# A change to a kernel

A Trainium2 kernel in raw Bass. Each change is traced through the code before it is run; then its result is given, and at the end why.

## The inputs

The reference program's inputs, by name, type and shape:

~~~text
x: float32 [2, 1024, 256]
ctx_1024: float32 [2, 77, 256]
L0_xattn_w_q: float32 [256, 256]
L0_xattn_w_k: float32 [256, 256]
L0_xattn_w_v: float32 [256, 256]
L0_xattn_w_o: float32 [256, 256]
L0_ffn_gate_w: float32 [8, 256]
L0_ffn_w1: float32 [8, 256, 256]
L0_ffn_w2: float32 [8, 256, 256]
L0_ffn_w3: float32 [8, 256, 256]
L0_ffn_sw1: float32 [256, 256]
L0_ffn_sw2: float32 [256, 256]
L0_ffn_sw3: float32 [256, 256]
L0_ffn_expert_bias: float32 [8]
~~~

## The kernel

This version passes the check below. Parts that the changes do not touch are left out, as marked.

~~~python
import numpy as np
import concourse.bass as bass
from concourse import mybir
F32 = mybir.dt.float32
F32R = mybir.dt.float32r
BF16 = mybir.dt.bfloat16
I32 = mybir.dt.int32
U32 = mybir.dt.uint32
ALU = mybir.AluOpType
ACT = mybir.ActivationFunctionType
AXX = mybir.AxisListType.X
P = 128
BATCH, SEQ, DIM = 2, 1024, 256
KEYS, HEADS = 77, 16
HD = DIM // HEADS
TOKENS = BATCH * SEQ
TILES = TOKENS // P
TILES_PER_BATCH = SEQ // P
KT = DIM // P
EXPERTS, TOPK = 8, 2
EPS = 1e-5
BANK = 512
HEADS_PER_BANK = 4
BANK_COLS = HEADS_PER_BANK * KEYS
HALF_COLS = HEADS * KEYS // 2
CHUNKS = -(-HEADS * KEYS // P)
WHOLE_CHUNKS, CHUNK_REST = divmod(HEADS * KEYS, P)
PCOLS = CHUNKS * P
VHEADS = 3
VN = CHUNKS * VHEADS
VW = VHEADS * HD
HV = HD + 1
VALUE_SPLIT = 8
SPLIT_FROM, SPLIT_PARTS = 2, (3, 3, 3, 3, 3, 2, 2, 2, 2, 2, 2)
SCATTERS = {7: (0,), 8: (1,), 9: (2,), 10: (3,), 11: (4,), 12: (5,), 13: (6,), 14: (7,), 15: (8,)}
SHARED_SPLIT = {9: (0,), 10: (1,), 13: (2,), 14: (3,)}
SPLIT_BESIDE = {2: 6, 3: 7, 13: 8, 17: 9, 21: 10, 25: 11, 47: 12, 48: 13, 49: 14, 50: 15}
HOME = (2, 3, 0, 1, 4, 5, 2, 3, 4, 5, 2, 3, 4, 5, 2, 3)
UP = 2 * DIM
EW = KT * UP + KT * DIM
REGION = TOKENS + P
EXPERT, SCORE, ID_EVEN, ID_ODD = DIM, DIM + 2, DIM + 4, DIM + 5
ROW = DIM + 6
ROW_BUFS = 8
LIST_BUFS = 4
RESULTS = TOPK * TOKENS
TILES_B = TOPK * TOKENS // P + EXPERTS - 1
PART = 512
PARTS = (EXPERTS + 1) * EW // PART
PART_ORDER = tuple(range(EXPERTS * EW // PART, PARTS)) + tuple(range(EXPERTS * EW // PART))
SHARED_PARTS = EW // PART
STAGES = 4
PIECE = 256
GROUPS = tuple((t, 2) for t in range(0, TILES, 2))
EARLY = 8
ITEMS = TILES + TILES_B
LAST_EXPERT = EARLY + TILES_B - 1
POOL_SUMS = 6
SUM_GROUPS = ((0, 2), (2, 2), (4, 2), (6, 2), (8, 2), (10, 2), (12, 2))
PSUM_TILES = (14, 15)
READS = SUM_GROUPS + tuple((t, 1) for t in PSUM_TILES)
SUMS_BESIDE = {ITEMS - 4: (0,), ITEMS - 3: (1, 2), ITEMS - 2: (3, 4), ITEMS - 1: (5, 6)}
LOGIT_COL, COUNT_COL = DIM, DIM + 32
RANK_COL, PEAK_COL = DIM, DIM
TABLE_LINKS, ROW_LINK = 18, 16
SPREAD_WITH = 4
PADS_WITH = 3 * STAGES
FAR, NO_EXPERT = float(EXPERTS * REGION + P), 100.0
ROUNDING = float(P << 23)
WARM_UP = 7
TURNED_BANK = (0, 2, 3)
def head_base(c):
    return min(P * c // KEYS, HEADS - VHEADS)
def group_ending(t):
    for g, (first, n) in enumerate(GROUPS):
        if first + n - 1 == t:
            return g
    return None
CHOICE, MASKS, PLACES = 4, 5, 5
def group_of(t):
    return max(g for g, (first, _) in enumerate(GROUPS) if first <= t)
def shared_tile(n):
    if n < EARLY:
        return n
    return n - TILES_B if n > LAST_EXPERT else None
def item_of(t):
    return t if t < EARLY else t + TILES_B
def split_beside(n):
    return SPLIT_BESIDE.get(n)
def need(eng, semaphore, value):
    if value > 0:
        eng.wait_ge(semaphore, value)
def live(t):
    return 0 <= t < TILES
def parts_at(i):
    if not 0 <= i - SPLIT_FROM < len(SPLIT_PARTS):
        return []
    done = sum(SPLIT_PARTS[:i - SPLIT_FROM])
    return list(range(done, done + SPLIT_PARTS[i - SPLIT_FROM]))
def cols(n, width=DIM):
    return bass.ds(n * width, width)
def v3(t, a):
    return t.rearrange("p (a b) -> p a b", a=a)
def tiles_of(tokens):
    return [tokens[b * SEQ:(b + 1) * SEQ, :].rearrange("(p t) d -> p t d", p=P) for b in range(BATCH)]
def rows_of(tokens, t, n):
    u = t % TILES_PER_BATCH
    return tiles_of(tokens)[t // TILES_PER_BATCH][:, u:u + n, :]
def layer_kernel(nc, x, xt, ctxt, wqt, wkt, wvt, wot, gatet, bias, wffn, out):
    def sb(name, n, dt=F32):
        return nc.alloc_sbuf_tensor(name, [P, n], dt)
    lists = nc.dram_tensor("lists", [EXPERTS * REGION + P, ROW], F32, kind="Internal").ap()
    results = nc.dram_tensor("results", [RESULTS + 2 * P, DIM], F32, kind="Internal").ap()
    resid = sb("resid", TILES * DIM)
    value_rows = nc.dram_tensor("value_rows", [BATCH, HEADS * KEYS, HD], F32, kind="Internal").ap()
# ... lines 116 to 132 left out
    w_hi = sb("w_hi", (EXPERTS + 1) * EW, F32R)
# ... lines 134 to 137 left out
    ident = sb("ident", P)
# ... lines 139 to 148 left out
    ids = sb("ids", TILES)
# ... lines 150 to 161 left out
    top8_i = sb("top8_i", 4 * EXPERTS, U32)
    onehot, picked, picked_r = (sb(n, 4 * TOPK * EXPERTS) for n in ("onehot", "picked", "picked_r"))
    chosen, ranks2, dest_f = (sb(n, 4 * TOPK) for n in ("chosen", "ranks2", "dest_f"))
# ... lines 165 to 167 left out
    rounded, padded, end_row = (sb(n, EXPERTS) for n in ("rounded", "padded", "end_row"))
    passed, passed_n = sb("passed", EXPERTS), sb("passed_n", EXPERTS)
    expert_p, before_p, row_f, row_0 = (sb(n, 1) for n in ("expert_p", "before_p", "row_f", "row_0"))
    spare, limit, blocked, region_e = (sb(n, EXPERTS) for n in ("spare", "limit", "blocked", "region_e"))
    limit_p, twice_p = sb("limit_p", 1), sb("twice_p", 1)
    column_i, row_i = sb("column_i", 1, I32), sb("row_i", 1, I32)
    tile_d, dump = sb("tile_d", 2 * TILES_B, BF16), sb("dump", TILES_B + 1)
    x2_hi, x2_lo = sb("x2_hi", 2 * DIM, F32R), sb("x2_lo", 2 * DIM, F32R)
    homes = [[v[:, a:a + DIM] for v in pair] for pair, a in (
# ... lines 177 to 180 left out
    h_hi, h_lo = sb("h_hi", DIM, F32R), sb("h_lo", DIM, F32R)
    v_raw = hid[0:KEYS, 0:BATCH * DIM]
    v_rows = v_rows0[:, :], act_s[:, 0:CHUNKS * HD]
    is_mine, shares = sb("is_mine", TOPK), sb("shares", TOPK)
    share, place = sb("share", TILES_B), sb("place", TILES_B, I32)
    list_rows = probs[:, 0:LIST_BUFS * ROW]
    y_rows = probs_t[:, 0:2 * DIM]
    expert_f, twice, no_place = (probs_t[:, 2 * DIM + n * TILES_B:2 * DIM + (n + 1) * TILES_B] for n in range(3))
    sum_tiles = w_hi[:, 0:TILES * TOPK * DIM].bitcast(F32).rearrange("p (t w) -> p t w", t=TILES)
    psum = nc.alloc_psum_tensor("psum", [P, 8 * BANK], F32)
    bank = [psum[:, n * BANK:(n + 1) * BANK] for n in range(8)]
    o_b, q_b, a_b, r_b = bank[4:8]
    hidden_b, ht_b, y_b = (bank[1], bank[0]), bank[3], bank[2]
    last_y = {PSUM_TILES[0]: bank[4], PSUM_TILES[1]: bank[6]}
    score_view = (psum[:, 0:4 * BANK].rearrange("p (g c) -> p g c", g=4)[:, :, 0:BANK_COLS]
                  .rearrange("p g (h k) -> p g h k", k=KEYS))
    s = {name: nc.alloc_semaphore(name) for name in (
# ... lines 198 to 203 left out
        "t2_ps t2_out gate_ps tanh_g route_step rank_ps rank_read place_step dest_done "
        "scat0 scat1 scat2 scat3 scat4 scat5 scat6 scat7 counts_ps dumps table_step expert_ps pad_out "
        "x2_high x2_low b_in0 b_in1 b_in2 b_in3 b_t_ps b_x_high b_x_low b_h_ps b_silu b_hid b_ht_ps b_h_high b_h_low b_y_ps "
        "b_added b_y b_mine b_share b_meta b_out0 b_out1 last_ps last_out "
        "c_in0 c_in1 c_in2 c_in3 c_in4 c_in5 c_in6 c_in7 c_in8 c_pool c_first c_sum c_out").split()}
    w_in, scat = [s[f"w_in{n}"] for n in range(STAGES)], [s[f"scat{n}"] for n in range(ROW_BUFS)]
    b_in, b_out = [s[f"b_in{n}"] for n in range(LIST_BUFS)], [s["b_out0"], s["b_out1"]]
    c_in = [s[f"c_in{n}"] for n in range(len(READS))]
    links_of = [2 + 2 * n + 6 for _, n in GROUPS]
    links_before = [sum(links_of[:g]) for g in range(len(GROUPS))]
    with nc.Block() as block:
        @block.sync
        def _(sp):
            x_tiles = tiles_of(x)
            resid_tiles = v3(resid[:, :], TILES)
            xt_tiles, turned = xt.rearrange("p (t d) -> p t d", d=DIM), v3(x_t[:, :], TILES)
            sp.dma_start(wk, wkt).then_inc(s["wk_in"], 16)
            sp.dma_start(turned[:, 0:1, :], xt_tiles[:, 0:1, :]).then_inc(s["xt0_in"], 16)
            sp.dma_start(resid_tiles[:, 0:1, :], x_tiles[0][:, 0:1, :]).then_inc(s["x0_in"], 16)
            sp.dma_start(turned[:, 1:3, :], xt_tiles[:, 1:3, :]).then_inc(s["xt1_in"], 16)
            sp.dma_start(resid_tiles[:, 1:3, :], x_tiles[0][:, 1:3, :]).then_inc(s["x1_in"], 16)
            sp.wait_ge(s["v_stored"], 16)
            sp.wait_ge(s["filled"], 17)
            for b in range(BATCH):
                to = v3(v_rows[b], CHUNKS)
                sp.dma_start(to[:, 0:WHOLE_CHUNKS, :], value_rows[b, 0:WHOLE_CHUNKS * P, :]
                             .rearrange("(c p) d -> p c d", p=P)).then_inc(s[f"v_in{b}"], 16)
                sp.dma_start(to[0:CHUNK_REST, WHOLE_CHUNKS, :],
                             value_rows[b, WHOLE_CHUNKS * P:, :]).then_inc(s[f"v_in{b}"], 16)
            sp.dma_start(turned[:, 3:9, :], xt_tiles[:, 3:9, :]).then_inc(s["xt2_in"], 16)
            sp.dma_start(wo[:, :], wot).then_inc(s["wo_in"], 16)
            sp.dma_start(resid_tiles[:, 3:TILES_PER_BATCH, :], x_tiles[0][:, 3:, :]).then_inc(s["x2_in"], 16)
            for n, part in enumerate(PART_ORDER):
                if n == STAGES:
                    sp.dma_start(turned[:, 9:, :], xt_tiles[:, 9:, :]).then_inc(s["xt3_in"], 16)
                    sp.dma_start(resid_tiles[:, TILES_PER_BATCH:, :], x_tiles[1]).then_inc(s["x3_in"], 16)
                if n == PADS_WITH:
                    sp.wait_ge(s["pads_done"], 4)
                    first_rows = lists[0:EXPERTS * REGION, :].rearrange("(e r) c -> r e c", e=EXPERTS)[0:P]
                    sp.dma_start(first_rows, pad_rows[:, :].unsqueeze(1)
                                 .to_broadcast([P, EXPERTS, ROW])).then_inc(s["pad_out"], 16)
                    sp.dma_start(lists[EXPERTS * REGION:, :], pad_rows[:, :]).then_inc(s["pad_out"], 16)
                need(sp, s["split_lo"], (n - STAGES + 1) * (PART // PIECE))
                sp.dma_start(w_stage[:, cols(n % STAGES, PART)],
                             wffn[:, cols(part, PART)]).then_inc(w_in[n % STAGES], 16)
            sp.wait_ge(s["table_step"], ROW_LINK)
            for n in range(ROW_BUFS):
                sp.wait_ge(scat[n], 16 * TOPK * (TILES // ROW_BUFS))
            for j in range(TILES_B):
                row = sp.value_load(row_i[j:j + 1, 0:1], min_val=0, max_val=EXPERTS * REGION)
                need(sp, s["b_t_ps"], j - LIST_BUFS + 1)
                need(sp, s["b_meta"], j - LIST_BUFS + 1)
                sp.dma_start(list_rows[:, cols(j % LIST_BUFS, ROW)],
                             lists[bass.ds(row, P), :]).then_inc(b_in[j % LIST_BUFS], 16)
            for par in range(2):
                sp.wait_ge(b_out[par], 16 * ((TILES_B + 1 - par) // 2))
            token_rows = results[0:RESULTS, :].rearrange("(t k) d -> t (k d)", k=TOPK)
            for n, (t, tiles) in enumerate(READS):
                sp.dma_start(sum_tiles[:, t:t + tiles, :], rows_of(token_rows, t, tiles)).then_inc(c_in[n], 16)
            for n, (t, tiles) in enumerate(SUM_GROUPS):
                sp.wait_ge(s["c_sum"], n + 1)
                sp.dma_start(rows_of(out, t, tiles), resid_tiles[:, t:t + tiles, :]).then_inc(s["c_out"], 16)
            sp.wait_ge(s["c_out"], 16 * len(READS))
        @block.gpsimd
        def _(pool):
            fills = ((ident, 0.0), (head_of, 1.0), (mean_of, 1.0 / DIM), (val_mask, 1.0), (upper, 1.0), (ones, 1.0),
# ... lines 270 to 273 left out
            for t, pitch, n, per_partition in ((iota_e, 1, EXPERTS, 0), (first_row, 0, 1, P)):
                pool.iota(t[:, :], pattern=[[pitch, n]], base=0, channel_multiplier=per_partition,
                          allow_small_or_imprecise_dtypes=True).then_inc(s["filled"], 1)
            pool.iota(ids[:, :], pattern=[[SEQ * TOPK, BATCH], [TOPK, TILES_PER_BATCH]], base=0,
                      channel_multiplier=TILES_PER_BATCH * TOPK,
                      allow_small_or_imprecise_dtypes=True).then_inc(s["filled"], 1)
            pool.iota(region_e[:, :], pattern=[[REGION, EXPERTS]], base=0, channel_multiplier=0,
                      allow_small_or_imprecise_dtypes=True).then_inc(s["filled"], 1)
            pool.wait_ge(s["filled"], 17)
            def cut(t, op, fill, base, pattern, per_partition):
                pool.affine_select(out=t, in_=t, compare_op=op, fill=fill, base=base, pattern=[pattern],
                                   channel_multiplier=per_partition).then_inc(s["masked"], 1)
            cut(ident[:, :], ALU.not_equal, 1.0, 0, [-1, P], 1)
            cut(head_of[:, :], ALU.is_ge, 0.0, 0, [-HD, 2 * HEADS_PER_BANK], 1)
# ... lines 288 to 308 left out
            def query_scale(t):
                pool.wait_ge(s["ln1_step"], 3 * (t + 1))
                pool.tensor_tensor(rstd1[:, t:t + 1], ve1[:, t:t + 1], minus_half[:, :],
                                   ALU.pow).then_inc(s["rstd1_done"], 1)
# ... lines 313 to 356 left out
            for j in range(TILES_B):
                par = j % 2
                pool.wait_ge(s["b_y"], j + 1)
                pool.indirect_dma_start(
                    results, bass.IndirectOffsetOnAxis(ap=place[:, j:j + 1], axis=0),
                    y_rows[:, cols(par)], None).then_inc(b_out[par], 16)
            for g in range(POOL_SUMS):
                t, tiles = SUM_GROUPS[g]
                rows_b = sum_tiles[:, t:t + tiles, :]
                pool.wait_ge(c_in[g], 16)
                pool.wait_ge(s["x2_low"], t + tiles)
                for u in range(tiles):
                    pool.tensor_tensor(x2_t[:, cols(t + u)], rows_b[:, u, 0:DIM], rows_b[:, u, DIM:],
                                       ALU.add).then_inc(s["c_pool"], 1)
        @block.scalar
        def _(act):
            act.dma_start(ctx_t, ctxt).then_inc(s["ctx_in"], 16)
# ... lines 374 to 376 left out
            act.dma_start(bias_b[:, :], bias.partition_broadcast(P)).then_inc(s["bias_in"], 16)
            def copied(to, source, ready, value, done):
                act.wait_ge(s[ready], value)
                act.activation(to, source, ACT.Copy).then_inc(s[done], 1)
# ... lines 381 to 383 left out
            def peaks(i):
                copied(peak_t[:, :], q_b[:, PEAK_COL:PEAK_COL + P], "peak_ps", i + 1, "peak_out")
# ... lines 386 to 392 left out
            def probs_out(i, g):
                n = min(BANK, PCOLS - BANK * g)
                copied(probs_t[:, BANK * g:BANK * g + n], bank[TURNED_BANK[g]][:, 0:n], "pt_ps", 3 * i + g + 1, "pt_out")
            def high_parts(parts):
                for n in parts:
                    act.wait_ge(w_in[n % STAGES], 16 * (n // STAGES + 1))
                    act.activation(w_hi[:, cols(PART_ORDER[n], PART)], w_stage[:, cols(n % STAGES, PART)],
                                   ACT.Copy).then_inc(s["split_hi"], 1)
            def tokens_t(t):
                copied(x2_t[:, cols(t)], r_b[:, 0:DIM], "t2_ps", t + 1, "t2_out")
# ... lines 403 to 409 left out
            def normed_rows(t):
                slot = t % ROW_BUFS
                act.wait_ge(s["rstd2_done"], 2 * t + 2)
                need(act, scat[slot], 16 * TOPK * (t // ROW_BUFS))
                act.activation(rows[:, slot * ROW:slot * ROW + DIM], resid[:, cols(t)], ACT.Identity,
                               scale=rstd2[:, t:t + 1], bias=shift2[:, t:t + 1]).then_inc(s["xn2_done"], 1)
            def shared_high(t):
                act.wait_ge(s["t2_out"], t + 1)
                before = [u for u in range(t) if HOME[u] == HOME[t]]
                if before:
                    act.wait_ge(s["b_h_ps"], item_of(before[-1]) + 1)
                elif HOME[t] >= 2:
                    act.wait_ge(s["s_ps"], TILES_PER_BATCH * (HOME[t] // 2))
                act.activation(shared_hi[t], x2_t[:, cols(t)], ACT.Copy).then_inc(s["x2_high"], 1)
            def x_high(j):
                act.wait_ge(s["b_t_ps"], j + 1)
                act.activation(x2_hi[:, cols(j % 2)], q_b[:, 0:DIM], ACT.Copy).then_inc(s["b_x_high"], 1)
            def silu(n):
                act.wait_ge(s["b_h_ps"], n + 1)
                need(act, s["b_hid"], n)
                gates = hidden_b[n % 2][:, 0:DIM]
                if shared_tile(n) is not None:
                    act.activation(act_s[:, :], gates, ACT.Silu).then_inc(s["b_silu"], 1)
                else:
                    j = n - EARLY
                    act.wait_ge(s["b_meta"], j + 1)
                    act.activation(act_s[:, :], gates, ACT.Silu, scale=share[:, j:j + 1]).then_inc(s["b_silu"], 1)
            def step_b(n):
                copied(h_hi[:, :], ht_b[:, 0:DIM], "b_ht_ps", n + 1, "b_h_high")
                if n + 3 < ITEMS and shared_tile(n + 3) is None:
                    x_high(n + 3 - EARLY)
                if n + 2 < ITEMS:
                    silu(n + 2)
                beside = split_beside(n)
                if beside is not None:
                    shared_high(beside)
                if shared_tile(n) is None:
                    j = n - EARLY
                    act.wait_ge(s["b_y_ps"], n + 1)
                    need(act, b_out[j % 2], (j - j % 2) * 8)
                    act.activation(y_rows[:, cols(j % 2)], y_b[:, 0:DIM], ACT.Copy,
                                   scale=share[:, j:j + 1]).then_inc(s["b_y"], 1)
# ... lines 452 to 495 left out
            silu(3)
            for n in range(2, ITEMS):
                step_b(n)
            for n, t in enumerate(PSUM_TILES):
                act.wait_ge(s["last_ps"], n + 1)
                act.activation(resid[:, cols(t)], last_y[t][:, 0:DIM], ACT.Copy).then_inc(s["last_out"], 1)
                act.wait_ge(s["last_out"], n + 1)
                act.dma_start(rows_of(out, t, 1), v3(resid[:, :], TILES)[:, t:t + 1, :]).then_inc(s["c_out"], 16)
        @block.vector
        def _(dve):
            tt, stt, ts = dve.tensor_tensor, dve.scalar_tensor_tensor, dve.tensor_scalar
# ... lines 507 to 522 left out
            def stats_first(t):
                first_of = {0: "x0_in", 1: "x1_in", 3: "x2_in", TILES_PER_BATCH: "x3_in"}
                if t in first_of:
                    dve.wait_ge(s[first_of[t]], 16)
                dve.bn_stats(stats1[:, :], resid[:, cols(t)]).then_inc(s["ln1_step"], 1)
            def stats_mean(t):
                dve.wait_ge(s["ln1_step"], 3 * t + 1)
                dve.bn_aggr(mv1[:, 2 * t:2 * t + 2], stats1[:, :]).then_inc(s["ln1_step"], 1)
            def stats_variance(t):
                dve.wait_ge(s["ln1_step"], 3 * t + 2)
                ts(ve1[:, t:t + 1], mv1[:, 2 * t + 1:2 * t + 2], EPS, None, ALU.add).then_inc(s["ln1_step"], 1)
# ... lines 534 to 539 left out
            def residual_mean(t):
                dve.wait_ge(s["ln2_step"], 4 * t + 1)
                dve.bn_aggr(mv2[:, 2 * t:2 * t + 2], stats2[:, :]).then_inc(s["ln2_step"], 1)
            def residual_variance(t):
                dve.wait_ge(s["ln2_step"], 4 * t + 2)
                ts(ve2[:, t:t + 1], mv2[:, 2 * t + 1:2 * t + 2], EPS, None, ALU.add).then_inc(s["ln2_step"], 1)
                ts(minus_mean[:, t:t + 1], mv2[:, 2 * t:2 * t + 1], -1.0, None, ALU.mult).then_inc(s["ln2_step"], 1)
# ... lines 547 to 553 left out
            def query_low(t):
                dve.wait_ge(s["q_high"], t + 1)
                tt(q_lo[:, :], q_b[:, 0:DIM], q_hi[:, :].bitcast(F32), ALU.subtract).then_inc(s["q_low"], 1)
            def route_choice(g):
# ... lines 558 to 569 left out
                for u in range(n):
                    dve.wait_ge(step, done + 3 + u)
                    dve.max_index(top8_i[:, cols(u, EXPERTS)], top8[:, cols(u, EXPERTS)],
                                  ranked[:, cols(u, EXPERTS)]).then_inc(step, 1)
            def route_masks(g):
                first, n = GROUPS[g]
# ... lines 576 to 578 left out
                step = s["route_step"]
                dve.wait_ge(step, done)
                dve.wait_ge(s["xn2_done"], first + n)
                dve.tensor_copy(v3(chosen[:, 0:n * TOPK], n),
                                v3(top8_i[:, 0:w], n)[:, :, 0:TOPK]).then_inc(step, 1)
                dve.wait_ge(step, done + 1)
                tt(hot, iota_e[:, :].unsqueeze(1).unsqueeze(1).to_broadcast([P, n, TOPK, EXPERTS]),
                   v3(chosen[:, 0:n * TOPK], n).unsqueeze(3).to_broadcast([P, n, TOPK, EXPERTS]),
                   ALU.is_equal).then_inc(step, 1)
                dve.wait_ge(step, done + 2)
                tt(picked[:, 0:2 * w].rearrange("p (t k e) -> p t k e", t=n, k=TOPK), hot,
                   v3(score[:, 0:w], n).unsqueeze(2).to_broadcast([P, n, TOPK, EXPERTS]),
                   ALU.mult).then_inc(step, 1)
                tt(v3(mask[:, first * EXPERTS:first * EXPERTS + w], n), hot[:, :, 0, :], hot[:, :, 1, :],
                   ALU.add).then_inc(step, 1)
                dve.wait_ge(step, done + 4)
                dve.tensor_reduce(meta[:, :, SCORE:SCORE + TOPK],
                                  picked[:, 0:2 * w].rearrange("p (t k e) -> p t k e", t=n, k=TOPK),
                                  axis=AXX, op=ALU.add).then_inc(step, 1)
                with nc.allow_low_precision(reason="counts of at most sixteen are exact in bf16"):
                    dve.tensor_reduce(mask_sum[:, cols(g + 1, EXPERTS)],
                                      mask[:, 0:first * EXPERTS + w].rearrange("p (t e) -> p e t", e=EXPERTS),
                                      axis=AXX, op=ALU.add).then_inc(step, 1)
            def ranks_picked(g):
                first, n = GROUPS[g]
                w = n * EXPERTS
                hot = onehot[:, 0:2 * w].rearrange("p (t k e) -> p t k e", t=n, k=TOPK)
                to = picked_r[:, 0:2 * w].rearrange("p (t k e) -> p t k e", t=n, k=TOPK)
                dve.wait_ge(s["rank_ps"], g + 1)
                tt(to, hot, v3(q_b[:, RANK_COL:RANK_COL + w], n).unsqueeze(2)
                   .to_broadcast([P, n, TOPK, EXPERTS]), ALU.mult).then_inc(s["rank_read"], 1)
# ... lines 610 to 623 left out
            def placed_rows(g):
                n = GROUPS[g][1]
                dve.wait_ge(s["place_step"], 4 * g + 3)
                stt(dest_f[:, 0:n * TOPK], chosen[:, 0:n * TOPK], float(REGION), ranks2[:, 0:n * TOPK],
                    ALU.mult, ALU.add).then_inc(s["place_step"], 1)
            def placed_last(g):
                first, n = GROUPS[g]
                dve.wait_ge(s["place_step"], 4 * g + 4)
                dve.tensor_copy(dest[:, first * TOPK:(first + n) * TOPK],
                                dest_f[:, 0:n * TOPK]).then_inc(s["dest_done"], 1)
            def placed(g):
                placed_ranks(g)
                placed_ids(g)
                placed_rows(g)
                placed_last(g)
            def shared_low(t):
                dve.wait_ge(s["x2_high"], t + 1)
                tt(shared_lo[t], x2_t[:, cols(t)], shared_hi[t].bitcast(F32),
                   ALU.subtract).then_inc(s["x2_low"], 1)
# ... lines 643 to 699 left out
            def x_low(j):
                par = j % 2
                dve.wait_ge(s["b_x_high"], j + 1)
                tt(x2_lo[:, cols(par)], q_b[:, 0:DIM], x2_hi[:, cols(par)].bitcast(F32),
                   ALU.subtract).then_inc(s["b_x_low"], 1)
            def hidden(n):
                par = n % 2
                dve.wait_ge(s["b_silu"], n + 1)
                need(dve, s["b_ht_ps"], n - 1)
                to, up = hid[:, cols(par)], hidden_b[par][:, DIM:2 * DIM]
                if shared_tile(n) is not None:
                    tt(to, act_s[:, :], up, ALU.mult).then_inc(s["b_hid"], 1)
                else:
                    j = n - EARLY
                    stt(to, up, share[:, j:j + 1], act_s[:, :], ALU.mult, ALU.mult).then_inc(s["b_hid"], 1)
            def h_low(n):
                dve.wait_ge(s["b_h_high"], n + 1)
                tt(h_lo[:, :], ht_b[:, 0:DIM], h_hi[:, :].bitcast(F32), ALU.subtract).then_inc(s["b_h_low"], 1)
            def shared_added(n):
                dve.wait_ge(s["b_y_ps"], n + 1)
                acc = resid[:, cols(shared_tile(n))]
                tt(acc, acc, y_b[:, 0:DIM], ALU.add).then_inc(s["b_added"], 1)
            def mine(j):
                buf = j % LIST_BUFS
                if j == 0:
                    dve.wait_ge(s["expert_ps"], 4)
                dve.wait_ge(b_in[buf], 16 * (j // LIST_BUFS + 1))
                a = buf * ROW
                ts(is_mine[:, :], list_rows[:, a + EXPERT:a + EXPERT + TOPK], expert_f[:, j:j + 1], None,
                   ALU.is_equal).then_inc(s["b_mine"], 1)
            def my_share(j):
                a = (j % LIST_BUFS) * ROW
                dve.wait_ge(s["b_mine"], j + 1)
                tt(shares[:, :], is_mine[:, :], list_rows[:, a + SCORE:a + SCORE + TOPK],
                   ALU.mult).then_inc(s["b_share"], 1)
                a += (ID_EVEN, ID_ODD)[j % 2]
                stt(place[:, j:j + 1], list_rows[:, a:a + 1], no_place[:, j:j + 1], is_mine[:, 1:2],
                    ALU.max, ALU.add).then_inc(s["b_share"], 1)
                dve.wait_ge(s["b_share"], 2 * (j + 1))
                tt(share[:, j:j + 1], shares[:, 0:1], shares[:, 1:2], ALU.add).then_inc(s["b_meta"], 1)
            def step_b(n):
                h_low(n)
                m = n + 3
                expert = m < ITEMS and shared_tile(m) is None
                if expert:
                    mine(m - EARLY)
                if expert:
                    x_low(m - EARLY)
                    my_share(m - EARLY)
                if n + 2 < ITEMS:
                    hidden(n + 2)
                beside = split_beside(n)
                if beside is not None:
                    shared_low(beside)
                if shared_tile(n) is not None and shared_tile(n) not in last_y:
                    shared_added(n)
            before, before_last, last = range(len(GROUPS) - 3, len(GROUPS))
            ranks_picked(before)
# ... lines 758 to 826 left out
            ts(twice[:, :], r_b[:, COUNT_COL + TILES_B:COUNT_COL + 2 * TILES_B], float(P), first_row[:, :],
               ALU.mult, ALU.is_gt).then_inc(s["expert_ps"], 1)
            dve.wait_ge(s["expert_ps"], 2)
            stt(expert_f[:, :], twice[:, :], NO_EXPERT, r_b[:, COUNT_COL:COUNT_COL + TILES_B],
                ALU.mult, ALU.add).then_inc(s["expert_ps"], 1)
            dve.wait_ge(s["dumps"], 1)
            tt(no_place[:, :], twice[:, :], dump[:, 0:TILES_B], ALU.mult).then_inc(s["expert_ps"], 1)
            def summed(g):
                t, tiles = SUM_GROUPS[g]
                acc, rows_b = v3(resid[:, :], TILES)[:, t:t + tiles, :], sum_tiles[:, t:t + tiles, :]
                if g < POOL_SUMS:
                    dve.wait_ge(s["c_pool"], t + tiles)
                    dve.wait_ge(s["b_added"], t + tiles)
                    tt(acc, acc, v3(x2_t[:, :], TILES)[:, t:t + tiles, :], ALU.add).then_inc(s["c_sum"], 1)
                    return
                dve.wait_ge(c_in[g], 16)
                dve.wait_ge(s["b_added"], t + tiles)
                tt(acc, acc, rows_b[:, :, 0:DIM], ALU.add).then_inc(s["c_first"], 1)
                dve.wait_ge(s["c_first"], g - POOL_SUMS + 1)
                tt(acc, acc, rows_b[:, :, DIM:], ALU.add).then_inc(s["c_sum"], 1)
            for n in range(SPREAD_WITH + 1, ITEMS):
                step_b(n)
                for g in SUMS_BESIDE.get(n, ()):
                    summed(g)
        @block.tensor
        def _(pe):
            mm = pe.matmul
            def product(to, stationary, moving, start=True, stop=True, group=True):
                (ah, al), (bh, bl) = stationary, moving
                mm(to, ah, bl, start=start, stop=False, skip_group_check=not group)
                mm(to, al, bh, start=False, stop=False, skip_group_check=not group)
                return mm(to, ah, bh, start=False, stop=stop and group, skip_group_check=not group)
            def transposed(to, source):
                for kt in range(KT):
                    last = pe.transpose(to[:, cols(kt, P)], source[:, cols(kt, P)], ident[:, :])
                return last
# ... lines 863 to 893 left out
            def peaks(t):
                pe.wait_ge(s["maxed"], t + 1)
                pe.transpose(q_b[:, PEAK_COL:PEAK_COL + P], row_max[:, :], ident[:, :]).then_inc(s["peak_ps"], 1)
# ... lines 897 to 905 left out
            def probs_transposed(t, lo, hi):
                for c in range(lo, hi):
                    last = pe.transpose(bank[TURNED_BANK[c // 4]][:, cols(c % 4, P)], probs[:, cols(c, P)], ident[:, :])
                    if c % 4 == 3 or c == CHUNKS - 1:
                        last.then_inc(s["pt_ps"], 1)
# ... lines 911 to 922 left out
            def attn_transposed(t):
                pe.wait_ge(s["normed"], t + 1)
                need(pe, s["x1_done"], t)
                transposed(a_b, attn).then_inc(s["at_ps"], 1)
# ... lines 927 to 967 left out
            def counted():
                mm(r_b[:, COUNT_COL:COUNT_COL + EXPERTS], ones[:, :],
                   mask_sum[:, cols(len(GROUPS), EXPERTS)]).then_inc(s["counts_ps"], 1)
            def experts_spread():
                pe.wait_ge(s["table_step"], TABLE_LINKS)
                mm(r_b[:, COUNT_COL:COUNT_COL + 2 * TILES_B], ones[:, :], tile_d[:, :]).then_inc(s["expert_ps"], 1)
# ... lines 974 to 1020 left out
            def rows_transposed(j):
                need(pe, s["b_x_low"], j)
                pe.wait_ge(b_in[j % LIST_BUFS], 16 * (j // LIST_BUFS + 1))
                transposed(q_b, list_rows[:, cols(j % LIST_BUFS, ROW)]).then_inc(s["b_t_ps"], 1)
            def first_column(n):
                if shared_tile(n) is not None:
                    return EXPERTS * EW
                j = n - EARLY
                return pe.value_load(column_i[j:j + 1, 0:1], min_val=0, max_val=(EXPERTS - 1) * EW)
            def gate_up(n, column, kts=range(KT)):
                t = shared_tile(n)
                if t is None:
                    pe.wait_ge(s["b_x_low"], n - EARLY + 1)
                    x = [v[:, cols((n - EARLY) % 2)] for v in (x2_hi, x2_lo)]
                else:
                    pe.wait_ge(s["x2_low"], t + 1)
                    x = shared_hi[t], shared_lo[t]
                for kt in kts:
                    last = product(hidden_b[n % 2], [v[:, cols(kt, P)] for v in x],
                                   [v[:, bass.ds(column + kt * UP, UP)] for v in (w_hi, w_lo)],
                                   start=kt == 0, stop=kt == KT - 1)
                if kts[-1] == KT - 1:
                    last.then_inc(s["b_h_ps"], 1)
            ahead = [EXPERTS * EW]
            def hidden_transposed(n):
                pe.wait_ge(s["b_hid"], n + 1)
                transposed(ht_b, hid[:, cols(n % 2)]).then_inc(s["b_ht_ps"], 1)
            def down(n, column):
                pe.wait_ge(s["b_h_low"], n + 1)
                to = last_y.get(shared_tile(n), y_b)
                for kt in range(KT):
                    last = product(to[:, 0:DIM], [v[:, cols(kt, P)] for v in (h_hi, h_lo)],
                                   [v[:, bass.ds(column + KT * UP + kt * DIM, DIM)] for v in (w_hi, w_lo)],
                                   start=kt == 0, stop=kt == KT - 1, group=to is y_b)
                last.then_inc(s["b_y_ps"], 1)
            def last_summed(n):
                t = PSUM_TILES[n]
                to, rows_b = last_y[t][:, 0:DIM], sum_tiles[:, t, :]
                mm(to, ident[:, :], resid[:, cols(t)], start=False, stop=False, skip_group_check=True)
                pe.wait_ge(c_in[len(SUM_GROUPS) + n], 16)
                mm(to, ident[:, :], rows_b[:, 0:DIM], start=False, stop=False, skip_group_check=True)
                mm(to, ident[:, :], rows_b[:, DIM:], start=False, stop=True,
                   skip_group_check=True).then_inc(s["last_ps"], 1)
            def step_b(n):
                hidden_transposed(n)
                if n + 3 < ITEMS and shared_tile(n + 3) is None:
                    if n + 3 == EARLY:
                        pe.wait_ge(s["split_lo"], PARTS * (PART // PIECE))
                    rows_transposed(n + 3 - EARLY)
                if n + 2 < ITEMS:
                    gate_up(n + 2, ahead[0])
                if n - 1 >= item_of(PSUM_TILES[0]):
                    last_summed(n - 1 - item_of(PSUM_TILES[0]))
                column = first_column(n)
                if n + 3 < ITEMS:
                    ahead[0] = first_column(n + 3)
                down(n, column)
# ... lines 1078 to 1108 left out
                step_b(n)
                if n == SPREAD_WITH:
                    experts_spread()
            last_summed(len(PSUM_TILES) - 1)
_OUT = ((BATCH, SEQ, DIM), "float32")
def _partition_first(w_t):
    n = w_t.shape[-1]
    return np.ascontiguousarray(w_t.reshape(KT, P, n).transpose(1, 0, 2).reshape(P, KT * n))
def kernel(**inputs):
# ... lines 1118 to 1123 left out
    def expert(w1, w3, w2):
        up = _partition_first(np.concatenate([w1.T, w3.T], axis=1))
        return np.concatenate([up, _partition_first(w2.T)], axis=1)
# ... lines 1127 to 1142 left out
    args = [nc.dram_tensor(n, v.shape, mybir.dt.from_np(v.dtype), kind="ExternalInput").ap()
            for n, v in arrays.items()]
    out = nc.dram_tensor("out_x", (TOKENS, DIM), mybir.dt.from_np(np.dtype(_OUT[1])), kind="ExternalOutput").ap()
# ... lines 1146 to 1149 left out
~~~

## The check

Each version is built for the chip and then run in the instruction-level simulator with its race detector on. The run must end, and the outputs must be finite and agree with the reference within bounds. A version can fail by a data race, a semaphore race, a deadlock, NaN or inf, wrong values, a read of memory that it has not written, or a refusal by the build. The simulator fills memory that was never written with NaN and refuses most reads of bytes that still belong to an earlier tile.

## Change 1, to the kernel above

~~~diff
--- before.py
+++ after.py
@@ -34,8 +34,8 @@
 SPLIT_FROM, SPLIT_PARTS = 2, (3, 3, 3, 3, 3, 2, 2, 2, 2, 2, 2)
 SCATTERS = {7: (0,), 8: (1,), 9: (2,), 10: (3,), 11: (4,), 12: (5,), 13: (6,), 14: (7,), 15: (8,)}
 SHARED_SPLIT = {9: (0,), 10: (1,), 13: (2,), 14: (3,)}
-SPLIT_BESIDE = {2: 6, 3: 7, 13: 8, 17: 9, 21: 10, 25: 11, 47: 12, 48: 13, 49: 14, 50: 15}
-HOME = (2, 3, 0, 1, 4, 5, 2, 3, 4, 5, 2, 3, 4, 5, 2, 3)
+SPLIT_BESIDE = {2: 6, 3: 7, 13: 8, 17: 9, 21: 10, 25: 11, 44: 12, 45: 13, 46: 14, 47: 15}
+HOME = (2, 3, 0, 1, 4, 5, 2, 3, 4, 5, 2, 3, 1, 0, 4, 5)
 UP = 2 * DIM
 EW = KT * UP + KT * DIM
 REGION = TOKENS + P
@@ -55,11 +55,14 @@
 EARLY = 8
 ITEMS = TILES + TILES_B
 LAST_EXPERT = EARLY + TILES_B - 1
-POOL_SUMS = 6
-SUM_GROUPS = ((0, 2), (2, 2), (4, 2), (6, 2), (8, 2), (10, 2), (12, 2))
-PSUM_TILES = (14, 15)
-READS = SUM_GROUPS + tuple((t, 1) for t in PSUM_TILES)
-SUMS_BESIDE = {ITEMS - 4: (0,), ITEMS - 3: (1, 2), ITEMS - 2: (3, 4), ITEMS - 1: (5, 6)}
+SUM_GROUPS = tuple((t, 2) for t in range(0, TILES, 2))
+POOL_SUMS = 4
+LOWER_BESIDE = {LAST_EXPERT: (0, 1), LAST_EXPERT + 1: (2,), LAST_EXPERT + 2: (3, 4), LAST_EXPERT + 3: (5, 6),
+                LAST_EXPERT + 4: (7,)}
+HIGHER_BESIDE = {LAST_EXPERT + 4: (4,), LAST_EXPERT + 5: (5,), LAST_EXPERT + 6: (6, 7)}
+LOWER_AT = {g: n for n, groups in LOWER_BESIDE.items() for g in groups}
+OUT_ORDER = (0, 1, 2, 4, 3, 5, 6)
+OUTS = len(OUT_ORDER) + 2
 LOGIT_COL, COUNT_COL = DIM, DIM + 32
 RANK_COL, PEAK_COL = DIM, DIM
 TABLE_LINKS, ROW_LINK = 18, 16
@@ -67,6 +70,7 @@
 PADS_WITH = 3 * STAGES
 FAR, NO_EXPERT = float(EXPERTS * REGION + P), 100.0
 ROUNDING = float(P << 23)
+ROUNDING_2 = float(2 * P << 23)
 WARM_UP = 7
 TURNED_BANK = (0, 2, 3)
 def head_base(c):
@@ -170,6 +174,7 @@
     expert_p, before_p, row_f, row_0 = (sb(n, 1) for n in ("expert_p", "before_p", "row_f", "row_0"))
     spare, limit, blocked, region_e = (sb(n, EXPERTS) for n in ("spare", "limit", "blocked", "region_e"))
     limit_p, twice_p = sb("limit_p", 1), sb("twice_p", 1)
+    lower_f, lower_i = sb("lower_f", 2), sb("lower_i", 2, I32)
     column_i, row_i = sb("column_i", 1, I32), sb("row_i", 1, I32)
     tile_d, dump = sb("tile_d", 2 * TILES_B, BF16), sb("dump", TILES_B + 1)
     x2_hi, x2_lo = sb("x2_hi", 2 * DIM, F32R), sb("x2_lo", 2 * DIM, F32R)
@@ -186,12 +191,11 @@
     list_rows = probs[:, 0:LIST_BUFS * ROW]
     y_rows = probs_t[:, 0:2 * DIM]
     expert_f, twice, no_place = (probs_t[:, 2 * DIM + n * TILES_B:2 * DIM + (n + 1) * TILES_B] for n in range(3))
-    sum_tiles = w_hi[:, 0:TILES * TOPK * DIM].bitcast(F32).rearrange("p (t w) -> p t w", t=TILES)
+    lower_tiles, higher_tiles = (v3(w_hi[:, cols(n, TILES * DIM)].bitcast(F32), TILES) for n in range(TOPK))
     psum = nc.alloc_psum_tensor("psum", [P, 8 * BANK], F32)
     bank = [psum[:, n * BANK:(n + 1) * BANK] for n in range(8)]
     o_b, q_b, a_b, r_b = bank[4:8]
     hidden_b, ht_b, y_b = (bank[1], bank[0]), bank[3], bank[2]
-    last_y = {PSUM_TILES[0]: bank[4], PSUM_TILES[1]: bank[6]}
     score_view = (psum[:, 0:4 * BANK].rearrange("p (g c) -> p g c", g=4)[:, :, 0:BANK_COLS]
                   .rearrange("p g (h k) -> p g h k", k=KEYS))
     s = {name: nc.alloc_semaphore(name) for name in (
@@ -204,12 +208,12 @@
         "t2_ps t2_out gate_ps tanh_g route_step rank_ps rank_read place_step dest_done "
         "scat0 scat1 scat2 scat3 scat4 scat5 scat6 scat7 counts_ps dumps table_step expert_ps pad_out "
         "x2_high x2_low b_in0 b_in1 b_in2 b_in3 b_t_ps b_x_high b_x_low b_h_ps b_silu b_hid b_ht_ps b_h_high b_h_low b_y_ps "
-        "b_added b_y b_mine b_share b_meta b_out0 b_out1 last_ps last_out "
-        "c_in0 c_in1 c_in2 c_in3 c_in4 c_in5 c_in6 c_in7 c_in8 c_pool c_first c_sum c_out").split()}
+        "b_added b_y b_mine b_share b_meta b_out0 b_out1 lower_step lower_in0 lower_in1 lower_sum "
+        "c_in0 c_in1 c_in2 c_in3 c_in4 c_in5 c_in6 c_in7 c_pool c_sum c_out").split()}
     w_in, scat = [s[f"w_in{n}"] for n in range(STAGES)], [s[f"scat{n}"] for n in range(ROW_BUFS)]
     b_in, b_out = [s[f"b_in{n}"] for n in range(LIST_BUFS)], [s["b_out0"], s["b_out1"]]
-    c_in = [s[f"c_in{n}"] for n in range(len(READS))]
-    links_of = [2 + 2 * n + 6 for _, n in GROUPS]
+    c_in, lower_in = [s[f"c_in{n}"] for n in range(len(SUM_GROUPS))], [s["lower_in0"], s["lower_in1"]]
+    links_of = [2 + 2 * n + 7 for _, n in GROUPS]
     links_before = [sum(links_of[:g]) for g in range(len(GROUPS))]
     with nc.Block() as block:
         @block.sync
@@ -255,15 +259,31 @@
                 need(sp, s["b_meta"], j - LIST_BUFS + 1)
                 sp.dma_start(list_rows[:, cols(j % LIST_BUFS, ROW)],
                              lists[bass.ds(row, P), :]).then_inc(b_in[j % LIST_BUFS], 16)
+            sp.wait_ge(s["lower_step"], 3)
+            scattered_before = [sp.value_load(lower_i[0:1, par:par + 1], min_val=8 * (TOKENS // P),
+                                              max_val=16 * ((TILES_B + 1) // 2)) for par in range(2)]
+            sp.wait_ge(b_out[0], scattered_before[0])
+            sp.wait_ge(b_out[1], scattered_before[1])
+            for b in range(BATCH):
+                t = b * TILES_PER_BATCH
+                sp.dma_start(lower_tiles[:, t:t + TILES_PER_BATCH, :],
+                             rows_of(results[0:TOKENS, :], t, TILES_PER_BATCH)).then_inc(lower_in[b], 16)
             for par in range(2):
                 sp.wait_ge(b_out[par], 16 * ((TILES_B + 1 - par) // 2))
-            token_rows = results[0:RESULTS, :].rearrange("(t k) d -> t (k d)", k=TOPK)
-            for n, (t, tiles) in enumerate(READS):
-                sp.dma_start(sum_tiles[:, t:t + tiles, :], rows_of(token_rows, t, tiles)).then_inc(c_in[n], 16)
             for n, (t, tiles) in enumerate(SUM_GROUPS):
-                sp.wait_ge(s["c_sum"], n + 1)
+                sp.dma_start(higher_tiles[:, t:t + tiles, :],
+                             rows_of(results[TOKENS:RESULTS, :], t, tiles)).then_inc(c_in[n], 16)
+            for g in OUT_ORDER:
+                t, tiles = SUM_GROUPS[g]
+                if g < POOL_SUMS:
+                    sp.wait_ge(s["c_pool"], g + 1)
+                else:
+                    sp.wait_ge(s["c_sum"], g - POOL_SUMS + 1)
                 sp.dma_start(rows_of(out, t, tiles), resid_tiles[:, t:t + tiles, :]).then_inc(s["c_out"], 16)
-            sp.wait_ge(s["c_out"], 16 * len(READS))
+            for t in range(TILES - 2, TILES):
+                sp.wait_ge(s["b_added"], t + 1)
+                sp.dma_start(rows_of(out, t, 1), resid_tiles[:, t:t + 1, :]).then_inc(s["c_out"], 16)
+            sp.wait_ge(s["c_out"], 16 * OUTS)
         @block.gpsimd
         def _(pool):
             fills = ((ident, 0.0), (head_of, 1.0), (mean_of, 1.0 / DIM), (val_mask, 1.0), (upper, 1.0), (ones, 1.0),
@@ -274,8 +294,8 @@
             for t, pitch, n, per_partition in ((iota_e, 1, EXPERTS, 0), (first_row, 0, 1, P)):
                 pool.iota(t[:, :], pattern=[[pitch, n]], base=0, channel_multiplier=per_partition,
                           allow_small_or_imprecise_dtypes=True).then_inc(s["filled"], 1)
-            pool.iota(ids[:, :], pattern=[[SEQ * TOPK, BATCH], [TOPK, TILES_PER_BATCH]], base=0,
-                      channel_multiplier=TILES_PER_BATCH * TOPK,
+            pool.iota(ids[:, :], pattern=[[SEQ, BATCH], [1, TILES_PER_BATCH]], base=0,
+                      channel_multiplier=TILES_PER_BATCH,
                       allow_small_or_imprecise_dtypes=True).then_inc(s["filled"], 1)
             pool.iota(region_e[:, :], pattern=[[REGION, EXPERTS]], base=0, channel_multiplier=0,
                       allow_small_or_imprecise_dtypes=True).then_inc(s["filled"], 1)
@@ -362,12 +382,10 @@
                     y_rows[:, cols(par)], None).then_inc(b_out[par], 16)
             for g in range(POOL_SUMS):
                 t, tiles = SUM_GROUPS[g]
-                rows_b = sum_tiles[:, t:t + tiles, :]
+                acc = v3(resid[:, :], TILES)[:, t:t + tiles, :]
                 pool.wait_ge(c_in[g], 16)
-                pool.wait_ge(s["x2_low"], t + tiles)
-                for u in range(tiles):
-                    pool.tensor_tensor(x2_t[:, cols(t + u)], rows_b[:, u, 0:DIM], rows_b[:, u, DIM:],
-                                       ALU.add).then_inc(s["c_pool"], 1)
+                pool.wait_ge(s["lower_sum"], g + 1)
+                pool.tensor_tensor(acc, acc, higher_tiles[:, t:t + tiles, :], ALU.add).then_inc(s["c_pool"], 1)
         @block.scalar
         def _(act):
             act.dma_start(ctx_t, ctxt).then_inc(s["ctx_in"], 16)
@@ -416,7 +434,9 @@
             def shared_high(t):
                 act.wait_ge(s["t2_out"], t + 1)
                 before = [u for u in range(t) if HOME[u] == HOME[t]]
-                if before:
+                if HOME[t] < 2 and t >= EARLY:
+                    act.wait_ge(s["b_h_ps"], LAST_EXPERT + 1 - (HOME[t] + TILES_B - 1) % 2)
+                elif before:
                     act.wait_ge(s["b_h_ps"], item_of(before[-1]) + 1)
                 elif HOME[t] >= 2:
                     act.wait_ge(s["s_ps"], TILES_PER_BATCH * (HOME[t] // 2))
@@ -496,11 +516,6 @@
             silu(3)
             for n in range(2, ITEMS):
                 step_b(n)
-            for n, t in enumerate(PSUM_TILES):
-                act.wait_ge(s["last_ps"], n + 1)
-                act.activation(resid[:, cols(t)], last_y[t][:, 0:DIM], ACT.Copy).then_inc(s["last_out"], 1)
-                act.wait_ge(s["last_out"], n + 1)
-                act.dma_start(rows_of(out, t, 1), v3(resid[:, :], TILES)[:, t:t + 1, :]).then_inc(s["c_out"], 16)
         @block.vector
         def _(dve):
             tt, stt, ts = dve.tensor_tensor, dve.scalar_tensor_tensor, dve.tensor_scalar
@@ -579,19 +594,21 @@
                 step = s["route_step"]
                 dve.wait_ge(step, done)
                 dve.wait_ge(s["xn2_done"], first + n)
-                dve.tensor_copy(v3(chosen[:, 0:n * TOPK], n),
-                                v3(top8_i[:, 0:w], n)[:, :, 0:TOPK]).then_inc(step, 1)
-                dve.wait_ge(step, done + 1)
+                best = v3(top8_i[:, 0:w], n)
+                for k, op in enumerate((ALU.min, ALU.max)):
+                    tt(v3(chosen[:, 0:n * TOPK], n)[:, :, k:k + 1], best[:, :, 0:1], best[:, :, 1:2],
+                       op).then_inc(step, 1)
+                dve.wait_ge(step, done + 2)
                 tt(hot, iota_e[:, :].unsqueeze(1).unsqueeze(1).to_broadcast([P, n, TOPK, EXPERTS]),
                    v3(chosen[:, 0:n * TOPK], n).unsqueeze(3).to_broadcast([P, n, TOPK, EXPERTS]),
                    ALU.is_equal).then_inc(step, 1)
-                dve.wait_ge(step, done + 2)
+                dve.wait_ge(step, done + 3)
                 tt(picked[:, 0:2 * w].rearrange("p (t k e) -> p t k e", t=n, k=TOPK), hot,
                    v3(score[:, 0:w], n).unsqueeze(2).to_broadcast([P, n, TOPK, EXPERTS]),
                    ALU.mult).then_inc(step, 1)
                 tt(v3(mask[:, first * EXPERTS:first * EXPERTS + w], n), hot[:, :, 0, :], hot[:, :, 1, :],
                    ALU.add).then_inc(step, 1)
-                dve.wait_ge(step, done + 4)
+                dve.wait_ge(step, done + 5)
                 dve.tensor_reduce(meta[:, :, SCORE:SCORE + TOPK],
                                   picked[:, 0:2 * w].rearrange("p (t k e) -> p t k e", t=n, k=TOPK),
                                   axis=AXX, op=ALU.add).then_inc(step, 1)
@@ -715,9 +732,29 @@
             def h_low(n):
                 dve.wait_ge(s["b_h_high"], n + 1)
                 tt(h_lo[:, :], ht_b[:, 0:DIM], h_hi[:, :].bitcast(F32), ALU.subtract).then_inc(s["b_h_low"], 1)
+            def lower_summed(g):
+                t, tiles = SUM_GROUPS[g]
+                acc = v3(resid[:, :], TILES)[:, t:t + tiles, :]
+                dve.wait_ge(lower_in[t // TILES_PER_BATCH], 16)
+                dve.wait_ge(s["b_added"], sum(item_of(u) <= LOWER_AT[g] for u in range(t + tiles)))
+                tt(acc, acc, lower_tiles[:, t:t + tiles, :], ALU.add).then_inc(s["lower_sum"], 1)
+            def higher_summed(g):
+                t, tiles = SUM_GROUPS[g]
+                acc = v3(resid[:, :], TILES)[:, t:t + tiles, :]
+                dve.wait_ge(c_in[g], 16)
+                dve.wait_ge(s["lower_sum"], g + 1)
+                if g < len(SUM_GROUPS) - 1:
+                    dve.wait_ge(s["b_added"], t + tiles)
+                tt(acc, acc, higher_tiles[:, t:t + tiles, :], ALU.add).then_inc(s["c_sum"], 1)
             def shared_added(n):
+                t = shared_tile(n)
                 dve.wait_ge(s["b_y_ps"], n + 1)
-                acc = resid[:, cols(shared_tile(n))]
+                g = t // 2
+                if LOWER_AT[g] < n:
+                    dve.wait_ge(s["lower_sum"], g + 1)
+                if g == len(SUM_GROUPS) - 1:
+                    dve.wait_ge(s["c_sum"], len(SUM_GROUPS) - POOL_SUMS)
+                acc = resid[:, cols(t)]
                 tt(acc, acc, y_b[:, 0:DIM], ALU.add).then_inc(s["b_added"], 1)
             def mine(j):
                 buf = j % LIST_BUFS
@@ -725,13 +762,13 @@
                     dve.wait_ge(s["expert_ps"], 4)
                 dve.wait_ge(b_in[buf], 16 * (j // LIST_BUFS + 1))
                 a = buf * ROW
-                ts(is_mine[:, :], list_rows[:, a + EXPERT:a + EXPERT + TOPK], expert_f[:, j:j + 1], None,
-                   ALU.is_equal).then_inc(s["b_mine"], 1)
+                ts(is_mine[:, :], list_rows[:, a + EXPERT:a + EXPERT + TOPK], expert_f[:, j:j + 1], float(TOKENS),
+                   ALU.is_equal, ALU.mult).then_inc(s["b_mine"], 1)
             def my_share(j):
                 a = (j % LIST_BUFS) * ROW
                 dve.wait_ge(s["b_mine"], j + 1)
-                tt(shares[:, :], is_mine[:, :], list_rows[:, a + SCORE:a + SCORE + TOPK],
-                   ALU.mult).then_inc(s["b_share"], 1)
+                stt(shares[:, :], is_mine[:, :], 1.0 / TOKENS, list_rows[:, a + SCORE:a + SCORE + TOPK],
+                    ALU.mult, ALU.mult).then_inc(s["b_share"], 1)
                 a += (ID_EVEN, ID_ODD)[j % 2]
                 stt(place[:, j:j + 1], list_rows[:, a:a + 1], no_place[:, j:j + 1], is_mine[:, 1:2],
                     ALU.max, ALU.add).then_inc(s["b_share"], 1)
@@ -751,7 +788,7 @@
                 beside = split_beside(n)
                 if beside is not None:
                     shared_low(beside)
-                if shared_tile(n) is not None and shared_tile(n) not in last_y:
+                if shared_tile(n) is not None:
                     shared_added(n)
             before, before_last, last = range(len(GROUPS) - 3, len(GROUPS))
             ranks_picked(before)
@@ -831,23 +868,17 @@
                 ALU.mult, ALU.add).then_inc(s["expert_ps"], 1)
             dve.wait_ge(s["dumps"], 1)
             tt(no_place[:, :], twice[:, :], dump[:, 0:TILES_B], ALU.mult).then_inc(s["expert_ps"], 1)
-            def summed(g):
-                t, tiles = SUM_GROUPS[g]
-                acc, rows_b = v3(resid[:, :], TILES)[:, t:t + tiles, :], sum_tiles[:, t:t + tiles, :]
-                if g < POOL_SUMS:
-                    dve.wait_ge(s["c_pool"], t + tiles)
-                    dve.wait_ge(s["b_added"], t + tiles)
-                    tt(acc, acc, v3(x2_t[:, :], TILES)[:, t:t + tiles, :], ALU.add).then_inc(s["c_sum"], 1)
-                    return
-                dve.wait_ge(c_in[g], 16)
-                dve.wait_ge(s["b_added"], t + tiles)
-                tt(acc, acc, rows_b[:, :, 0:DIM], ALU.add).then_inc(s["c_first"], 1)
-                dve.wait_ge(s["c_first"], g - POOL_SUMS + 1)
-                tt(acc, acc, rows_b[:, :, DIM:], ALU.add).then_inc(s["c_sum"], 1)
+            ends = end_row[:, EXPERTS - 2:EXPERTS - 1]
+            ts(lower_f[:, 0:1], ends, P / 2, ROUNDING_2, ALU.add, ALU.add).then_inc(s["lower_step"], 1)
+            ts(lower_f[:, 1:2], ends, -P / 2, ROUNDING_2, ALU.add, ALU.add).then_inc(s["lower_step"], 1)
+            dve.wait_ge(s["lower_step"], 2)
+            ts(lower_i[:, :], lower_f[:, :], -ROUNDING_2, 16.0 / (2 * P), ALU.add, ALU.mult).then_inc(s["lower_step"], 1)
             for n in range(SPREAD_WITH + 1, ITEMS):
                 step_b(n)
-                for g in SUMS_BESIDE.get(n, ()):
-                    summed(g)
+                for g in LOWER_BESIDE.get(n, ()):
+                    lower_summed(g)
+                for g in HIGHER_BESIDE.get(n, ()):
+                    higher_summed(g)
         @block.tensor
         def _(pe):
             mm = pe.matmul
@@ -1047,20 +1078,11 @@
                 transposed(ht_b, hid[:, cols(n % 2)]).then_inc(s["b_ht_ps"], 1)
             def down(n, column):
                 pe.wait_ge(s["b_h_low"], n + 1)
-                to = last_y.get(shared_tile(n), y_b)
                 for kt in range(KT):
-                    last = product(to[:, 0:DIM], [v[:, cols(kt, P)] for v in (h_hi, h_lo)],
+                    last = product(y_b[:, 0:DIM], [v[:, cols(kt, P)] for v in (h_hi, h_lo)],
                                    [v[:, bass.ds(column + KT * UP + kt * DIM, DIM)] for v in (w_hi, w_lo)],
-                                   start=kt == 0, stop=kt == KT - 1, group=to is y_b)
+                                   start=kt == 0, stop=kt == KT - 1)
                 last.then_inc(s["b_y_ps"], 1)
-            def last_summed(n):
-                t = PSUM_TILES[n]
-                to, rows_b = last_y[t][:, 0:DIM], sum_tiles[:, t, :]
-                mm(to, ident[:, :], resid[:, cols(t)], start=False, stop=False, skip_group_check=True)
-                pe.wait_ge(c_in[len(SUM_GROUPS) + n], 16)
-                mm(to, ident[:, :], rows_b[:, 0:DIM], start=False, stop=False, skip_group_check=True)
-                mm(to, ident[:, :], rows_b[:, DIM:], start=False, stop=True,
-                   skip_group_check=True).then_inc(s["last_ps"], 1)
             def step_b(n):
                 hidden_transposed(n)
                 if n + 3 < ITEMS and shared_tile(n + 3) is None:
@@ -1069,8 +1091,6 @@
                     rows_transposed(n + 3 - EARLY)
                 if n + 2 < ITEMS:
                     gate_up(n + 2, ahead[0])
-                if n - 1 >= item_of(PSUM_TILES[0]):
-                    last_summed(n - 1 - item_of(PSUM_TILES[0]))
                 column = first_column(n)
                 if n + 3 < ITEMS:
                     ahead[0] = first_column(n + 3)
@@ -1109,7 +1129,6 @@
                 step_b(n)
                 if n == SPREAD_WITH:
                     experts_spread()
-            last_summed(len(PSUM_TILES) - 1)
 _OUT = ((BATCH, SEQ, DIM), "float32")
 def _partition_first(w_t):
     n = w_t.shape[-1]
~~~

### Trace

1. The hunks, in order.
   - Constants: SPLIT_BESIDE and HOME send tiles 12..15 to homes 1, 0, 4, 5 at items 44..47. SUM_GROUPS becomes eight pairs and POOL_SUMS 4. LOWER_BESIDE, HIGHER_BESIDE, OUT_ORDER and ROUNDING_2 are new.
   - Allocation: `lower_f` and `lower_i`; `lower_tiles` and `higher_tiles` over w_hi replace `sum_tiles`; `last_y` goes.
   - Semaphores: four out, four in; `links_of` +7.
   - SP: early load of the lower half, then higher loads, then outputs.
   - Pool: `ids` pitch; sums into resid.
   - Act: a wait in `shared_high`; tail removed.
   - DVE: `chosen` by min/max, `mine`, `my_share`, sums, lower counts.
   - PE: `last_summed` removed; `down` always uses y_b.

2. Sizes. TILES_B = 32 + 7 = 39, ITEMS = 55 and LAST_EXPERT = 46. Items 47..54 are tiles 8..15. EW = 1536. `lower_tiles` is w_hi columns 0..4095 (experts 0, 1 and part of 2). `higher_tiles` is 4096..8191 (experts 2 to 5). The shared weights start at 12288 and are untouched. SBUF grows by a few bytes.

3. Routing links. The block now issues min, max, hot, picked, mask, score reduce and mask_sum, which is seven. Its waits are done+2 (both halves of `chosen`), done+3 (hot) and done+5 (picked and mask). The count agrees with `2 + 2 * n + 7`. The operands `best[:, :, 0:1]` and the output are [P, n, 1], and a VectorE min on U32 values below 8 is exact in fp32. `route_choice` and the start of `route_masks` are left out; `links_before` is rebuilt from `links_of`.

4. Is a row's place right? `ids` is 1024b + 8p + u, the token number that `rows_of` uses with "(p t)". `is_mine` is 0 or 2048, and `max(id, no_place) + is_mine[:, 1:2]` gives id for the lower expert and id + 2048 for the higher. `shares` multiplies by 1/2048, a power of two, so it is exact. A row marked twice has `expert_f` raised by 100, so `is_mine` is 0 and the dump place stays. The pad rows' contents are not printed.

5. Which tiles must precede the lower load? The two choices differ, so expert 7 is never the minimum. Rows 0..2047 are complete after expert 6, and `ends = end_row[:, 6:7]`, whose computation is left out; its name and this use fit a running end in multiples of 128. At 2^31 the fp32 step is 256. With ends = 128m, adding 64 rounds to 256*ceil(m/2), and adding -64 rounds to 256*floor(m/2). For m = 33 that is 4288 to 4352 (17) and 4160 to 4096 (16). Multiplying by 16/256 gives 272 and 256. The bounds 128 and 320 hold, since m lies in 16..39. The conversion waits `lower_step` 2 and SP waits 3.

6. Can those counts be met by other increments? Each b_out gets one scatter at a time: Act's `need(act, b_out[j % 2], (j - j % 2) * 8)` holds back y(j), and so scatter j, until the previous scatter of that parity has landed. A value of 16k therefore means exactly the first k scatters. This is the exact-count condition that the Trainium skill's DMA page asks of a shared semaphore.

7. Does the lower load overwrite live weights, or read rows still being written? Reaching the counts means that every tile of experts 0..6 was scattered, after its `b_y`, after PE's `down`. Columns 0..4095 then have no reader left, while expert 7 reads from 10752. Later scatters write only rows from 2048 up, or dump rows. The column of an unused tile is computed in left-out lines; `expert_f` and `column_i` show nothing that sends one back to expert 0. The higher load waits for both full counts (320 and 304).

8. Homes. Tile 12, home 1, waits b_h_ps ≥ 47 - (1 + 38) % 2 = 46, so item 45 (j = 37, parity 1) has been read. Tile 13, home 0, waits 47, item 46 (j = 38, parity 0). That fits homes 0 and 1 being the two halves of x2_hi/x2_lo; the list itself is left out. Tile 14 follows tile 8 and waits 48; tile 15 follows tile 9 and waits 49. Act reaches these after silu(46..49), which wait 47..50, so none blocks. `shared_low` comes after x2_high, and PE first needs tile 12 in step 49.

9. Deadlock at step 46? DVE waits on lower_in[0], which needs scatter 38 at the very most. Scatter 38 needs y(38), in Act step 46. That needs `down(46)`, hence h_low(46), hidden(48) and shared_low(14), all issued by DVE before its wait. PE's gate_up(48) needs x2_low 10, long done. SP gets there after its last list load, j = 38, whose `b_meta` need is 35. Every link lies before the wait, so the chain ends.

10. Orders on resid. `lower_summed` runs 0..7, so `lower_sum` g+1 is exact. The b_added waits are 2, 4, 6, 8, 10, 11, 11, 12.
    - g = 4 runs after step 48, where tile 9 has made it 10.
    - g = 5, after step 49, sees 11; tile 11 at item 50 then waits lower_sum 6.
    - Tiles 12 and 13 wait 7. Tiles 14 and 15 wait 8 and also c_sum 4.
    - `higher_summed` 4, 5, 6, 7 come after steps 50, 51, 52, 52, with b_added 10, 12, 14 and none. c_sum 4 therefore precedes shared_added(53), and no wait points forward.

    Tile numbers below 8 have LOWER_AT ≥ 46, so early additions gain no wait.

11. Pool sums. For g = 0..3 `lower_sum` g+1 implies that all shared additions to those tiles are done. Pool is then the only writer, and its operands are SBUF only. The removed x2_low wait guarded the removed x2_t write.

12. Outputs. c_pool g+1 and c_sum g-3 name the finished groups. Tiles 14 and 15 wait b_added 15 and 16, their last additions. Nine DMAs match OUTS = 9, and all sixteen tiles are covered once.

13. y_b now also serves tiles 14 and 15. down(54) waits b_h_low 55, and DVE issues h_low(54) after shared_added(53). The ScalarE/VectorE queues are strict FIFO by the Trainium skill's PSUM page, so the bank has been read first. With `last_summed` gone, its waits and bank-4/6 groups go together.

14. Weighing. No fault is established. The riskiest access is the lower load into w_hi and out of `results` while expert 7 still runs; `sp.wait_ge(b_out[0], scattered_before[0])` and its twin close it, given that `end_row` is the running tile end. The remaining doubt is in unprinted lines: end_row, pad rows and unused tiles' columns. The forecast is that the run ends with correct outputs.

Verdict before the run: it passes the check (chance of passing: 82 in 100).

### Result

The version passed the check. It also gave the right result on a Trainium2 chip.

## Why change 1 passed

A near version deadlocked:

~~~text
DeadlockException: Deadlock detected!
simulate(): machine quiescent with 45 timeline(s) still parked — deadlock:
  core 0 I-2263: parked on SemWait { wait: SyncWait { sync_type: semaphore, id: 194, ant_name: Some("b_ht_ps"), wait_mode: sem_ge_imm, wait_value: Some(52), wait_reg: None }, receive_overhead_ns: 8 }
  core 0 I-3643: parked on SemWait { wait: SyncWait { sync_type: semaphore, id: 208, ant_name: Some("lower_sum"), wait_mode: sem_ge_imm, wait_value: Some(6), wait_reg: None }, receive_overhead_ns: 7 }
[cut]
~~~

From that version to this one:

~~~diff
--- before.py
+++ after.py
@@ -61,7 +61,7 @@
                 LAST_EXPERT + 4: (7,)}
 HIGHER_BESIDE = {LAST_EXPERT + 4: (4,), LAST_EXPERT + 5: (5,), LAST_EXPERT + 6: (6, 7)}
+LOWER_AT = {g: n for n, groups in LOWER_BESIDE.items() for g in groups}
 OUT_ORDER = (0, 1, 2, 4, 3, 5, 6)
 OUTS = len(OUT_ORDER) + 2
-ADDED_LATER = 5
 LOGIT_COL, COUNT_COL = DIM, DIM + 32
 RANK_COL, PEAK_COL = DIM, DIM
@@ -261,8 +261,8 @@
                              lists[bass.ds(row, P), :]).then_inc(b_in[j % LIST_BUFS], 16)
             sp.wait_ge(s["lower_step"], 3)
-            for par in range(2):
-                scattered_before = sp.value_load(lower_i[0:1, par:par + 1], min_val=8 * (TOKENS // P),
-                                                 max_val=16 * ((TILES_B + 1) // 2))
-                sp.wait_ge(b_out[par], scattered_before)
+            scattered_before = [sp.value_load(lower_i[0:1, par:par + 1], min_val=8 * (TOKENS // P),
+                                              max_val=16 * ((TILES_B + 1) // 2)) for par in range(2)]
+            sp.wait_ge(b_out[0], scattered_before[0])
+            sp.wait_ge(b_out[1], scattered_before[1])
             for b in range(BATCH):
                 t = b * TILES_PER_BATCH
@@ -737,6 +737,5 @@
                 acc = v3(resid[:, :], TILES)[:, t:t + tiles, :]
                 dve.wait_ge(lower_in[t // TILES_PER_BATCH], 16)
-                if g < ADDED_LATER:
-                    dve.wait_ge(s["b_added"], t + tiles)
+                dve.wait_ge(s["b_added"], sum(item_of(u) <= LOWER_AT[g] for u in range(t + tiles)))
                 tt(acc, acc, lower_tiles[:, t:t + tiles, :], ALU.add).then_inc(s["lower_sum"], 1)
             def higher_summed(g):
@@ -752,5 +751,5 @@
                 dve.wait_ge(s["b_y_ps"], n + 1)
                 g = t // 2
-                if g >= ADDED_LATER:
+                if LOWER_AT[g] < n:
                     dve.wait_ge(s["lower_sum"], g + 1)
                 if g == len(SUM_GROUPS) - 1:
~~~

The order most easily broken is DVE's own: a shared-tile addition and a lower sum for the same group sit on one queue. Tile 10 belongs to group 5 and is item 49. `LOWER_BESIDE` puts `lower_summed(5)` after `step_b(49)`, so `shared_added(49)` comes first.

`if LOWER_AT[g] < n:` tests 49 < 49, so no wait is placed. `lower_summed(5)` then waits b_added 11, tiles 0 to 10. Tile 11, item 50, tests 49 < 50 and waits lower_sum 6, which was issued earlier.

The near version tested `if g >= ADDED_LATER:` with ADDED_LATER = 5. Tile 10 therefore waited lower_sum 6, whose sixth increment is `lower_summed(5)`, later on the same queue. I-3643, parked on lower_sum 6, is most likely that wait. I-2263, on b_ht_ps 52, is likely Act's copy for item 51. PE's transpose for 51 follows `down(50)`, which needs `h_low(50)`, queued behind the stuck DVE wait.

The rule comes from the code and the message: an in-order queue cannot pass a wait whose increment it issues later. The Trainium skill's PSUM page calls VectorE's queue strict FIFO.

The trace in hindsight. Step 9 overstates its chain: y(38) needs `down(46)` and `h_low(46)`, but neither `hidden(48)` nor `shared_low(14)`, which only precede DVE's wait on its queue. Step 10 decided the case. Recounted, its b_added waits are 2, 4, 6, 8, 10, 11, 11, 12. "no wait points forward" holds for lower_sum at items 50 (6), 51 and 52 (7), 53 and 54 (8), and for c_sum 4 after step 52. Step 9 closes the other cycle, at item 46. Step 5's 272 and 256 for m = 33 recount correctly.

Steps 5 and 7 leaned on the unprinted `end_row` and unused tiles' columns, step 8 on the unprinted home list, steps 3 and 4 on left-out routing lines and pad rows. The simulator pass and the right result on the chip settle these for the inputs run; other expert splits are not run.

To carry over. When two accumulations into one buffer are interleaved on one in-order engine by a schedule table, derive each one's wait from the issue positions, and check by hand the item where both fall in the same step.
